# A change to a kernel

A Trainium2 kernel in raw Bass. Each change is traced through the code before it is run; then its result is given, and at the end why.

## The inputs

The reference program's inputs, by name, type and shape:

~~~text
L0_attn_x: float32 [2, 1024, 128]
L0_attn_Wq: float32 [512, 128]
L0_attn_Wk: float32 [512, 128]
L0_attn_Wv: float32 [1024, 128]
L0_attn_Wa: float32 [1024, 128]
L0_attn_ba: float32 [1024]
L0_attn_Wb: float32 [8, 128]
L0_attn_bb: float32 [8]
L0_attn_Wg: float32 [1024, 128]
L0_attn_Wo: float32 [128, 1024]
L0_attn_qc_w: float32 [512, 1, 4]
L0_attn_qc_b: float32 [512]
L0_attn_kc_w: float32 [512, 1, 4]
L0_attn_kc_b: float32 [512]
L0_attn_vc_w: float32 [1024, 1, 4]
L0_attn_vc_b: float32 [1024]
L0_attn_ln_w: float32 [128]
L0_attn_ln_b: float32 [128]
L0_ffn_router_w: float32 [8, 128]
L0_ffn_w1: float32 [128, 1536]
L0_ffn_w2: float32 [1536, 128]
L1_attn_w_kv_down: float32 [128, 128]
L1_attn_w_kv_up: float32 [128, 2048]
L1_attn_w_q: float32 [128, 1024]
L1_attn_w_out: float32 [1024, 128]
L1_ffn_W_router: float32 [128, 8]
L1_ffn_b_router: float32 [8]
L1_ffn_W1: float32 [8, 128, 512]
L1_ffn_b1: float32 [8, 512]
L1_ffn_W2: float32 [8, 512, 128]
L1_ffn_b2: float32 [8, 128]
~~~

## The kernel

This version passes the check below. Parts that the changes do not touch are left out, as marked.

~~~python
from contextlib import ExitStack
import concourse.bass as bass
from concourse import mybir
F32 = mybir.dt.float32
BF16 = mybir.dt.bfloat16
I32, U32 = mybir.dt.int32, mybir.dt.uint32
ALU = mybir.AluOpType
ACT = mybir.ActivationFunctionType
AX = mybir.AxisListType
P = 128
B, T, C = 2, 1024, 128
NT = B * T // P
H, DK, DV, TAPS = 8, 64, 128, 4
G = H * DK // P
# ... lines 15 to 17 left out
NC = TS // CH
BK = 4
NB = CH // BK
# ... lines 21 to 26 left out
        self.order = self.items(slots)
# ... lines 28 to 37 left out
    def kept(self, count):
        f, n = divmod(count, len(self.order))
        if f >= NS:
            f, n = NS - 1, count - (NS - 1) * len(self.order)
        filled = self.order * f + self.order_of(f)[:n]
        vector = filled[-1] in self.by_vector
        return vector, sum((item in self.by_vector) == vector for item in filled)
class Chain:
    def __init__(self, engine, semaphore):
        self.engine, self.semaphore, self.count = engine, semaphore, 0
    def step(self, instruction):
        self.count += 1
        instruction.then_inc(self.semaphore, 1)
        self.engine.wait_ge(self.semaphore, self.count)
def stage_end(nc, sems):
    numbers = sorted(s.num for s in sems)
    first = [n for n in numbers if n - 1 not in numbers]
    last = [n for n in numbers if n + 1 not in numbers]
    for lo, hi in zip(first, last):
        nc.gpsimd.sem_clear(range(lo, hi + 1))
    nc.all_engine_barrier()
def make_constants(nc, pool, made, cst):
    ch = Chain(pool, made)
    select = nc.gpsimd.affine_select
    for name, value in (("ident", 1.0), ("centre", 1.0 / P - 1.0)):
        fill = 0.0 if name == "ident" else 1.0 / P
        ch.step(nc.gpsimd.memset(cst[name][:, :], value))
        ch.step(select(out=cst[name][:, :], in_=cst[name][:, :], pattern=[[-1, P]], compare_op=ALU.is_equal,
                       fill=fill, base=0, channel_multiplier=1))
# ... lines 67 to 75 left out
    for part in range(2):
# ... lines 77 to 93 left out
        ch.step(select(out=v, in_=v, pattern=[[-2 * BK, G]], compare_op=ALU.is_ge, fill=0.0, base=0,
                       channel_multiplier=1))
        ch.step(select(out=v, in_=v, pattern=[[2 * BK, G]], compare_op=ALU.is_ge, fill=0.0, base=2 * BK - 1,
                       channel_multiplier=-1))
    ch.step(nc.gpsimd.memset(cst["above_diag"][:, :], 0.0))
    ch.step(select(out=cst["above_diag"][:, :], in_=cst["above_diag"][:, :], pattern=[[-1, P]],
                   compare_op=ALU.is_ge, fill=-1e30, base=0, channel_multiplier=1))
    ch.step(nc.gpsimd.memset(cst["lower"][:, :, :], 1.0))
    ch.step(select(out=cst["lower"][:, :, :], in_=cst["lower"][:, :, :], pattern=[[1, NE], [-1, NE]],
                   compare_op=ALU.is_gt, fill=0.0, base=0, channel_multiplier=0))
    ch.step(nc.gpsimd.memset(cst["ident16"][:, :], 1.0))
    ch.step(select(out=cst["ident16"][:, :], in_=cst["ident16"][:, :], pattern=[[-1, P]],
                   compare_op=ALU.is_equal, fill=0.0, base=0, channel_multiplier=1))
def delta_attention(nc, cst, ps, d, res):
    with ExitStack() as ctx:
        def sb(name, shape, dt=F32):
            return ctx.enter_context(nc.sbuf_tensor(name, shape, dt))
# ... lines 111 to 115 left out
        N = B * TS
        HALF = 4 * N
        PAD = LOOK + 1
        xT = sb("xT", [P, B, PAD + T])
# ... lines 120 to 158 left out
                def _(pool):
                    nc.gpsimd.memset(xT[:, :, 0:PAD], 0.0)
                    nc.gpsimd.memset(res[:, 0, :], 0.0)
                    make_constants(nc, pool, cst_made, cst)
                    nc.gpsimd.memset(mt[:, :, :, :, :], 0.0)
# ... lines 164 to 196 left out
        sq = sb("sq", [P, H * N])
# ... lines 198 to 209 left out
        S = {n: sem("a_" + n) for n in names.split()}
# ... lines 211 to 215 left out
        dve_chain, pool_chain = sem("a_dve_chain"), sem("a_pool_chain")
# ... lines 217 to 232 left out
        BANKS = (3, 6, 7)
# ... lines 234 to 390 left out
        tt, ts, stt = nc.vector.tensor_tensor, nc.vector.tensor_scalar, nc.vector.scalar_tensor_tensor
# ... lines 392 to 459 left out
        def pool_prepare(pool, ring, f, nx, part, after=None):
# ... lines 461 to 559 left out
            def _(sp):
                sp_spread_rates(sp, only_pre, 0, 0)
                sp_store_ends(sp, only_pre, 0, 0)
                sp.wait_ge(S["ends_stored"], 16)
                sp.wait_ge(load_late, 16 * 2)
            @block.scalar
            def _(act):
                for item in only_pre.order:
                    act_item(act, only_pre, 0, 0, item)
                for half in range(2):
                    act_diagonal(act, 0, 0, half)
                act.wait_ge(w_ready[0], 1)
                nc.scalar.copy(kt[:, 0, :], first_products[:, 2 * P:3 * P]).then_inc(wt_kept[0], 1)
# ... lines 573 to 629 left out
                def turn(cc, b, i):
                    pe.wait_ge(w_ready[b], NB * cc + i + 1)
                    if turned:
                        pe.wait_ge(*turned[-1])
                    pe.transpose(ps[:, 2, 0:P], w[:, b, :, :, :].rearrange("p i h s -> p (i h s)"),
                                 cst["ident"][:, :]).then_inc(wt_ready[b], 1)
                    turned.append((wt_kept[b], NB * cc + i + 1))
# ... lines 637 to 814 left out
        E = {n: sem("a_end_" + n) for n in ends_of}
        with nc.Block() as block:
            @block.tensor
            def _(pe):
# ... lines 819 to 824 left out
                of = o[:, 1, :, :, :].rearrange("p h b t -> p (h b t)")
                for k in range(2):
                    pe.matmul(ps[:, k, :], lhsT=cst["centre"][:, :], rhs=of[:, k * HALF:(k + 1) * HALF], start=True,
                              stop=True).then_inc(E["centred"], 1)
# ... lines 829 to 834 left out
                pe.wait_ge(E["squared"], 2)
# ... lines 836 to 842 left out
            def _(act):
                def norm(k, values):
                    act.wait_ge(E["scaled"], 2 * k + 2)
                    nc.scalar.activation(values, values, ACT.Identity, bias=ln_b[:, 0:1], scale=ln_w[:, 0:1]).then_inc(
                        E["normed"], 1)
                for k in range(2):
                    part = slice(k * HALF, (k + 1) * HALF)
                    act.wait_ge(E["centred"], k + 1)
                    nc.scalar.activation(sq_last[:, part], ps[:, k, :], ACT.Square).then_inc(E["squared"], 1)
                    nc.scalar.copy(cs_last[:, part], ps[:, k, :])
                act.wait_ge(E["var_done"], 1)
                nc.scalar.copy(var_rows[:, :], ps[:, 4, 0:PART]).then_inc(E["var_kept"], 1)
                norm(0, cs[:, :])
                for k in range(2):
                    act.wait_ge(E["gate_done"], k + 1)
                    nc.scalar.activation(gate_last[:, k * HALF:(k + 1) * HALF], ps[:, 2 + k, :], ACT.Tanh, scale=0.5).then_inc(
# ... lines 859 to 861 left out
            def _(pool):
                ch = Chain(pool, pool_chain)
                pool_rstd(pool, ch, both, 0)
# ... lines 865 to 875 left out
            def _(dve):
                def scale(values, factors):
                    for k in range(2):
                        part = slice(k * HALF, (k + 1) * HALF)
                        nc.vector.tensor_tensor(values[:, part], values[:, part], factors[:, part], ALU.mult).then_inc(
                            E["scaled"], 1)
# ... lines 882 to 887 left out
                def add(n):
                    dve.wait_ge(E["out_done"], n + 1)
                    tile = res[:, NS - 1 + n:NS + n, :]
                    nc.vector.tensor_tensor(tile, tile, ps[:, 6 + n, 0:C].unsqueeze(1), ALU.add)
                scale(cs, sq)
                gating(0, cs, gate)
                add(0)
                dve.wait_ge(S["rstd_in"], 16)
                scale(cs_last, sq_last)
                dve.wait_ge(E["gate_kept"], 2)
# ... lines 898 to 1168 stand in the diff
def softmax_attention(nc, ctx, cst, ps, weights, xT, yT, blank):
    HD = AH * AD
    wdown, wq, wkv = weights
    with ExitStack() as own:
        def sb(n, shape, dt=F32):
            return own.enter_context(nc.sbuf_tensor("b_" + n, shape, dt))
        def sem(n):
            return ctx.enter_context(nc.semaphore("b_" + n))
# ... lines 1177 to 1181 left out
        nmax, total, inv = sb("nmax", [P, 2, 4]), sb("total", [P, 2, 4]), sb("inv", [P, 2, 4])
# ... lines 1183 to 1189 left out
        s_done, max_done, exp_done, recip_done, spread_done, t_done, t_kept_a, t_kept_v, o_done, recip_kept, y_done = (
            sem(n) for n in ("s_done", "max_done", "exp_done", "recip_done", "spread_done", "t_done", "t_kept_a",
# ... lines 1192 to 1199 left out
        def tiles(w, long):
# ... lines 1201 to 1204 left out
        def chunks(w):
            out = []
            for long in (False, True):
                n = 2 * tiles(w, long)
                for c in range((n + 3) // 4):
                    out.append((long, 4 * c, min(4 * c + 4, n), (1, 3, 0, 2)[c] if long else 4 + c))
            return out
        CHUNKS = 5
        by_scalar = (False, True, False, True, False)
        def kept_chunk(w, c):
            count = sum(x == by_scalar[c] for x in by_scalar)
# ... lines 1216 to 1219 left out
        ROUND = [("q", 0), ("v", 0), ("q", 1), ("q", 2), ("v", 1), ("q", 3), ("k", 0), ("v", 2), ("k", 1), ("k", 2),
# ... lines 1221 to 1227 left out
        def kept_until(hp, n):
            mine = ROUND[:n]
            done = sum(p[0] == "v" for p in mine)
            return 8 * hp + len(mine) - done, 4 * hp + done
        with nc.Block() as block:
            @block.tensor
            def _(pe):
                def project(hp, bank, piece):
                    kind, m = piece
# ... lines 1237 to 1242 left out
                    else:
                        for t in range(4):
                            n = 4 * m + t
                            mm = pe.matmul(bank[:, t * P:(t + 1) * P], lhsT=latT[:, n * P:(n + 1) * P],
                                           rhs=wkv[:, HD + hp * P:HD + (hp + 1) * P], start=True, stop=True,
                                           skip_group_check=True)
# ... lines 1249 to 1451 left out
BLOCKS = TOP * NT // HALVES + NE - 1
STRETCH = NE * SLOTS + NE * P
ROW = C + 1
J = F1 // P
DOWN = F1 + J + C
def sparse_experts(nc, ctx, cst, ps, wout, yT, res, xT, weights, loads, blank, out):
    w1, w2, wr, br = weights
    GT, PARTS = 4, NT // 4
    PG, K, AHEAD = PARTS // HALVES, HALVES * BLOCKS, 8
    LOWEST = -3.0e38
    x_dram, y_dram = blank
    with ExitStack() as own:
        def sb(n, shape, dt=F32):
            return own.enter_context(nc.sbuf_tensor("s_" + n, shape, dt))
# ... lines 1466 to 1469 left out
        S = {n: ctx.enter_context(nc.semaphore("s_" + n)) for n in names}
# ... lines 1471 to 1474 left out
        before, ones = sb("before", [P, P]), sb("ones", [P, P])
        count_i, count = sb("count_i", [P, BLOCKS], I32), sb("count", [P, BLOCKS])
        small_i, region, order = sb("small_i", [P, 2, NE], I32), sb("region", [P, NE]), sb("order", [P, NE])
        place = sb("place", [P, GT, TOP, NT // GT, 1], I32)
        total, mean, var, std = (sb(n, [P, NT]) for n in ("total", "mean", "var", "std"))
        sq = sb("sq", [P, NT, C])
        score, hit, first, second = (sb(n, [P, GT, NE]) for n in ("score", "hit", "first", "second"))
        best = sb("best", [P, NT, TOP])
        where = sb("where", [P, GT])
        chosen = sb("chosen", [P, PARTS, TOP, GT, NE])
# ... lines 1485 to 1497 left out
        hT = sb("hT", [P, 2, J, P])
# ... lines 1499 to 1501 left out
        wide, square = [P, GT, C], [P, GT, NE]
        def of(x, s):
            return x[:, GT * s:GT * s + GT]
        def small(s):
            return ps[:, 1, 0:256] if s == PARTS - 1 else ps[:, 6 + s % 2, 0:256]
        def hidden(k, j):
            return ps[:, 6 + k % 2, j * P:(j + 1) * P] if j < J - 1 else ps[:, 2 + k % 2, 0:P]
# ... lines 1509 to 1512 left out
        with nc.Block() as block:
# ... lines 1514 to 1679 left out
                def squares(s):
                    act.wait_ge(S["centred"], s + 1)
                    nc.scalar.activation(of(sq, s), of(res, s), ACT.Square).then_inc(S["squared"], 1)
                def root(s):
                    act.wait_ge(S["summed"], s + 1)
                    nc.scalar.activation(of(std, s), of(var, s), ACT.Sqrt, bias=cst["eps"][:, 0:1], scale=1.0 / C).then_inc(
                        S["rooted"], 1)
                def keep_x(s):
                    act.wait_ge(S["turned"], s + 1)
                    nc.scalar.copy(xT[:, s * GT * P:(s + 1) * GT * P], ps[:, 4 + s % 2, :]).then_inc(S["xT_kept"], 1)
                    for w in range(TOP):
                        nc.scalar.copy(row[:, :, w, s, 0:C], of(res, s)).then_inc(S["row_kept"], 1)
# ... lines 1692 to 1728 left out
            def _(dve):
# ... lines 1730 to 1734 left out
                def centre(s, done):
                    ch.step(reduce(of(total, s), of(res, s), axis=AX.X, op=ALU.add))
                    ch.step(ts(of(mean, s), of(total, s), 1.0 / C, None, ALU.mult))
                    tt(of(res, s), of(res, s), of(mean, s).unsqueeze(2).to_broadcast(wide), ALU.subtract).then_inc(S[done], 1)
                def variance(s, squared, done):
                    dve.wait_ge(S[squared], s + 1)
                    reduce(of(var, s), of(sq, s), axis=AX.X, op=ALU.add).then_inc(S[done], 1)
                def scale(s, rooted, done):
                    dve.wait_ge(S[rooted], s + 1)
                    ch.step(nc.vector.reciprocal(of(std, s), of(std, s)))
                    tt(of(res, s), of(res, s), of(std, s).unsqueeze(2).to_broadcast(wide), ALU.mult).then_inc(S[done], 1)
# ... lines 1746 to 1820 left out
                def keep_y(k):
# ... lines 1822 to 1824 left out
                    tt(yb[:, k % AHEAD, :], ps[:, k % 2, 0:C], w2s[:, k % 3, F1 + J:DOWN], ALU.add).then_inc(S["y_kept"], 1)
                def share_out():
                    dve.wait_ge(S["exp_done"], 1)
# ... lines 1828 to 1834 left out
                def mix_part(s):
                    dve.wait_ge(yl_in[s], 16)
                    for w in range(TOP):
                        for n in range(GT * s, GT * s + GT):
                            last = nc.vector.scalar_tensor_tensor(out=res[:, n, :], in0=yl[:, n, w, :], scalar=share[:, w, n:n + 1],
# ... lines 1840 to 1852 left out
                dve.wait_ge(S["wr_in"], 16 * len(loads[0]))
# ... lines 1854 to 1893 left out
                        mix(n)
                keep_y(K - 1)
                finish(0, PARTS - PG)
                for s in range(PARTS - PG, PARTS):
                    mix_part(s)
                    centre(s, "out_centred")
                    if s > PARTS - PG:
                        variance(s - 1, "out_squared", "out_summed")
# ... lines 1902 to 1908 stand in the diff
        def sb(name, shape, dt=F32):
            return ctx.enter_context(nc.sbuf_tensor(name, shape, dt))
        ps = ctx.enter_context(nc.psum_tensor("ps", [P, 8, 512], F32))
        cst = {"ident": sb("ident", [P, P]), "centre": sb("centre", [P, P]), "mean_col": sb("mean_col", [P, 1]), "minus_half": sb("minus_half", [P, H]), "mean_rows": sb("mean_rows", [P, 32]),
               "head_sum": sb("head_sum", [P, 32]), "head_masks": sb("head_masks", [P, 2, P]), "eps": sb("eps", [P, 1]),
               "pair_rows": sb("pair_rows", [P, G]), "lower": sb("lower", [P, NE, NE]),
               "above_diag": sb("above_diag", [P, P], BF16),
               "ident16": sb("ident16", [P, P], BF16)}
        stream = sb("stream", [P, 1 + NT, C])
# ... lines 1918 to 1940 stand in the diff
        x_dram = nc.dram_tensor("slots_dram", (rows_sent, ROW), F32).ap()
        y_dram = nc.dram_tensor("out_rows_dram", (TOP * NT * P + rows_sent, C), F32).ap()
        softmax_attention(nc, ctx, cst, ps, (wdown, wq, wkv), xT, yT, (fill, zero, x_dram))
        w1, w2, wr = sb("f1_w1", [C, NE * F1]), sb("f1_w2", [P, NE * DOWN]), sb("f1_wr", [C, NE])
        br = sb("f1_br", [P, NE])
        route_pairs = [(wr[:, :], d["f1_wr"]), (br[:, :], d["f1_br"].partition_broadcast(P))]
        down = w2[:, :].rearrange("p (e f) -> p e f", e=NE)
        f1_pairs = [(w1[:, :].rearrange("c (e f) -> c e f", e=NE), d["f1_w1"]),
# ... lines 1949 to 1984 left out
~~~

## The check

Each version is built for the chip and then run in the instruction-level simulator with its race detector on. The run must end, and the outputs must be finite and agree with the reference within bounds. A version can fail by a data race, a semaphore race, a deadlock, NaN or inf, wrong values, a read of memory that it has not written, or a refusal by the build. The simulator fills memory that was never written with NaN and refuses most reads of bytes that still belong to an earlier tile.

## Change 1, to the kernel above

~~~diff
--- before.py
+++ after.py
@@ -898,271 +898,302 @@
                 gating(1, cs_last, gate_last)
                 add(1)
         stage_end(nc, every + list(E.values()))
-def layer_norm(nc, ctx, cst, ps, res, xT, name, loads=(), arrived=(), out=None):
-    GT = 4
-    groups = range(NT // GT)
+NE = 8
+TOP = 2
+F0_WIDTHS = [128] * 4 + [256] * 4
+def first_experts(nc, ctx, cst, ps, res, xT, weights, loads):
+    w1, w2, wr = weights
+    GT, PARTS, RING = 4, NT // 4, 4
+    LOWEST = -3.0e38
+    tiles = [w // P for w in F0_WIDTHS]
+    first = [sum(tiles[:e]) for e in range(NE + 1)]
+    total_tiles, last = first[NE], NE * PARTS - 1
+    KINDS = "VAG"
     with ExitStack() as own:
         def sb(n, shape, dt=F32):
-            return own.enter_context(nc.sbuf_tensor(f"{name}_{n}", shape, dt))
-        total, mean, var, std = (sb(n, [P, NT]) for n in ("total", "mean", "var", "std"))
-        sq = sb("sq", [P, NT, C])
-        centred, squared, summed, rooted, done, turned, stored, chain = (
-            ctx.enter_context(nc.semaphore(f"{name}_{n}")) for n in
-            ("centred", "squared", "summed", "rooted", "done", "turned", "stored", "chain"))
-        wide = [P, GT, C]
-        def of(x, g):
-            return x[:, GT * g:GT * g + GT]
+            return own.enter_context(nc.sbuf_tensor("e_" + n, shape, dt))
+        names = ("order_made wr_in w_in late_in centred0 squared0 summed0 rooted0 inverted0 done0 turned0 kept0 logits scored weighed "
+                 "centred1 squared1 summed1 rooted1 inverted1 done1 turned1 kept1 up relu_done rect_v rect_a rect_g down added "
+                 "chain pool_chain").split()
+        S = {n: ctx.enter_context(nc.semaphore("e_" + n)) for n in names}
+        order_i, order = sb("order_i", [P, NE], I32), sb("order", [P, NE])
+        total, mean, var, std = (sb(n, [P, 2, NT]) for n in ("total", "mean", "var", "std"))
+        sq = sb("sq", [P, 2, GT, C])
+        score, left, hit = sb("score", [P, GT, NE]), sb("left", [P, GT, NE]), sb("hit", [P, GT, NE])
+        chosen = sb("chosen", [P, 2, GT, NE])
+        best, where = sb("best", [P, GT]), sb("where", [P, GT])
+        comb = sb("comb", [P, NT, NE])
+        relu = sb("relu", [P, RING, 512])
+        hT = sb("hT", [P, 2, 2, 512])
+        wide, square = [P, GT, C], [P, GT, NE]
+        def of(x, s):
+            return x[:, GT * s:GT * s + GT]
+        def chunks(E):
+            s, e = divmod(E, NE)
+            return [(m, s * total_tiles + m) for m in range(first[e], first[e + 1])]
+        def until(E):
+            return E // NE * total_tiles + first[E % NE + 1]
+        def kind(M):
+            return KINDS[M % 3]
+        def kept(k, count):
+            return sum(kind(M) == k for M in range(count))
+        def rect_of(k):
+            return S["rect_" + k.lower()]
+        def place(E, m):
+            return hT[:, E % 2, m - first[E % NE], :]
         with nc.Block() as block:
             @block.sync
             def _(sp):
-                for semaphore, pairs in loads:
+                for semaphore, pairs in zip(("wr_in", "w_in", "late_in"), loads):
                     for dst, src in pairs:
-                        sp.dma_start(dst, src).then_inc(semaphore, 16)
-                for semaphore, transfers in arrived:
-                    sp.wait_ge(semaphore, 16 * transfers)
-                if out is not None:
-                    for g in groups:
-                        sp.wait_ge(done, g + 1)
-                        sp.dma_start(of(out, g), of(res, g)).then_inc(stored, 16)
-                    sp.wait_ge(stored, 16 * len(groups))
+                        sp.dma_start(dst, src).then_inc(S[semaphore], 16)
+                sp.wait_ge(S["late_in"], 16 * len(loads[2]))
+            @block.tensor
+            def _(pe):
+                def turn(s, k):
+                    pe.wait_ge(S[f"done{k}"], s + 1)
+                    if k == 1 and s < PARTS - 1:
+                        pe.wait_ge(S["kept0"], s + 2)
+                    if k == 1 and s:
+                        pe.wait_ge(S["kept1"], s)
+                    if k == 0 and s >= 2:
+                        pe.wait_ge(S["kept1"], s - 1)
+                    for t in range(GT):
+                        mm = pe.transpose(ps[:, 6, t * P:(t + 1) * P], res[:, GT * s + t, :], cst["ident"][:, :])
+                    mm.then_inc(S[f"turned{k}"], 1)
+                def logit(s):
+                    pe.wait_ge(S["kept0"], s + 1)
+                    if s == 0:
+                        pe.wait_ge(S["wr_in"], 16 * len(loads[0]))
+                    for t in range(GT):
+                        n = GT * s + t
+                        mm = pe.matmul(ps[:, 7, t * NE:(t + 1) * NE], lhsT=xT[:, n * P:(n + 1) * P], rhs=wr[:, :], start=True,
+                                       stop=True, skip_group_check=True)
+                    mm.then_inc(S["logits"], 1)
+                def up(E):
+                    s = E // NE
+                    pe.wait_ge(S["kept0"], s + 1)
+                    if E == 0:
+                        pe.wait_ge(S["w_in"], 16 * len(loads[1]))
+                    for m, M in chunks(E):
+                        if M >= 4:
+                            if kind(M - 4) == "V":
+                                pe.wait_ge(S["rect_v"], kept("V", M - 3))
+                            else:
+                                pe.wait_ge(S["relu_done"], M - 3)
+                        pe.matmul(ps[:, M % 4, :], lhsT=w1[:, m * P:(m + 1) * P], rhs=xT[:, s * 512:(s + 1) * 512], start=True,
+                                  stop=True).then_inc(S["up"], 1)
+                def down(E):
+                    e = E % NE
+                    for k in KINDS:
+                        if kept(k, until(E)):
+                            pe.wait_ge(rect_of(k), kept(k, until(E)))
+                    if E >= 2:
+                        pe.wait_ge(S["added"], GT * (E - 1))
+                    for t in range(GT):
+                        for j in range(tiles[e]):
+                            mm = pe.matmul(ps[:, 4 + E % 2, t * P:(t + 1) * P], lhsT=hT[:, E % 2, j, t * P:(t + 1) * P],
+                                           rhs=w2[:, first[e] + j, :], start=(j == 0), stop=(j == tiles[e] - 1),
+                                           skip_group_check=True)
+                    mm.then_inc(S["down"], 1)
+                turn(0, 0)
+                logit(0)
+                up(0)
+                for E in range(last + 1):
+                    s, e = divmod(E, NE)
+                    if E < last:
+                        up(E + 1)
+                    down(E)
+                    if e == 3 and s + 1 < PARTS:
+                        turn(s + 1, 0)
+                    if e == 4 and s + 1 < PARTS:
+                        logit(s + 1)
+                    if e == 6 and s:
+                        turn(s - 1, 1)
+                turn(PARTS - 1, 1)
+            @block.scalar
+            def _(act):
+                def squares(s, k):
+                    act.wait_ge(S[f"centred{k}"], s + 1)
+                    if s or k:
+                        act.wait_ge(S[f"summed{k}"], s)
+                    nc.scalar.activation(sq[:, k, :, :], of(res, s), ACT.Square).then_inc(S[f"squared{k}"], 1)
+                def root(s, k):
+                    act.wait_ge(S[f"summed{k}"], s + 1)
+                    nc.scalar.activation(of(std[:, k], s), of(var[:, k], s), ACT.Sqrt, bias=cst["eps"][:, 0:1],
+                                         scale=1.0 / C).then_inc(S[f"rooted{k}"], 1)
+                def keep_x(s, k):
+                    act.wait_ge(S[f"turned{k}"], s + 1)
+                    if k:
+                        act.wait_ge(S["down"], NE * (s + 1))
+                    nc.scalar.copy(xT[:, s * GT * P:(s + 1) * GT * P], ps[:, 6, :]).then_inc(S[f"kept{k}"], 1)
+                def sigmoid(s):
+                    act.wait_ge(S["logits"], s + 1)
+                    if s:
+                        act.wait_ge(S["weighed"], s)
+                    nc.scalar.activation(score[:, :, :], ps[:, 7, 0:GT * NE].rearrange("p (t e) -> p t e", t=GT),
+                                         ACT.Sigmoid).then_inc(S["scored"], 1)
+                def rectify(E):
+                    for m, M in chunks(E):
+                        act.wait_ge(S["up"], M + 1)
+                        if M >= RING:
+                            act.wait_ge(rect_of(kind(M - RING)), kept(kind(M - RING), M - RING + 1))
+                        nc.scalar.activation(relu[:, M % RING, :], ps[:, M % 4, :], ACT.Relu).then_inc(S["relu_done"], 1)
+                        if kind(M) == "A":
+                            act.wait_ge(S["relu_done"], M + 1)
+                            if E >= 2:
+                                act.wait_ge(S["down"], E - 1)
+                            nc.scalar.activation(place(E, m), relu[:, M % RING, :], ACT.Square).then_inc(S["rect_a"], 1)
+                squares(0, 0)
+                root(0, 0)
+                keep_x(0, 0)
+                sigmoid(0)
+                rectify(0)
+                for E in range(last + 1):
+                    s, e = divmod(E, NE)
+                    if E < last:
+                        rectify(E + 1)
+                    if s + 1 < PARTS:
+                        if e == 1:
+                            squares(s + 1, 0)
+                        if e == 2:
+                            root(s + 1, 0)
+                        if e == 4:
+                            keep_x(s + 1, 0)
+                    if s:
+                        if e == 4:
+                            squares(s - 1, 1)
+                        if e == 5:
+                            root(s - 1, 1)
+                        if e == 7:
+                            keep_x(s - 1, 1)
+                    if e == 5 and s + 1 < PARTS:
+                        sigmoid(s + 1)
+                squares(PARTS - 1, 1)
+                root(PARTS - 1, 1)
+                keep_x(PARTS - 1, 1)
+            @block.gpsimd
+            def _(pool):
+                def scale(s, k):
+                    pool.wait_ge(S[f"inverted{k}"], s + 1)
+                    nc.gpsimd.tensor_tensor(of(res, s), of(res, s), of(std[:, k], s).unsqueeze(2).to_broadcast(wide),
+                                            ALU.mult).then_inc(S[f"done{k}"], 1)
+                def rectify(E):
+                    for m, M in chunks(E):
+                        if kind(M) == "G":
+                            pool.wait_ge(S["relu_done"], M + 1)
+                            if E >= 2:
+                                pool.wait_ge(S["down"], E - 1)
+                            nc.gpsimd.tensor_tensor(place(E, m), relu[:, M % RING, :], relu[:, M % RING, :], ALU.mult).then_inc(
+                                S["rect_g"], 1)
+                ch = Chain(pool, S["pool_chain"])
+                ch.step(nc.gpsimd.iota(order_i[:, :], pattern=[[-1, NE]], base=NE, channel_multiplier=0))
+                nc.gpsimd.tensor_copy(order[:, :], order_i[:, :]).then_inc(S["order_made"], 1)
+                rectify(0)
+                for E in range(last + 1):
+                    s, e = divmod(E, NE)
+                    if E < last:
+                        rectify(E + 1)
+                    if e == 2 and s + 1 < PARTS:
+                        scale(s + 1, 0)
+                    if e == 5 and s:
+                        scale(s - 1, 1)
             @block.vector
             def _(dve):
-                ch = Chain(dve, chain)
-                for g in groups:
-                    ch.step(nc.vector.tensor_reduce(of(total, g), of(res, g), axis=AX.X, op=ALU.add))
-                    ch.step(nc.vector.tensor_scalar(of(mean, g), of(total, g), 1.0 / C, None, ALU.mult))
-                    nc.vector.tensor_tensor(of(res, g), of(res, g), of(mean, g).unsqueeze(2).to_broadcast(wide),
-                                            ALU.subtract).then_inc(centred, 1)
-                for g in groups:
-                    dve.wait_ge(squared, g + 1)
-                    nc.vector.tensor_reduce(of(var, g), of(sq, g), axis=AX.X, op=ALU.add).then_inc(summed, 1)
-                for g in groups:
-                    dve.wait_ge(rooted, g + 1)
-                    ch.step(nc.vector.reciprocal(of(std, g), of(std, g)))
-                    nc.vector.tensor_tensor(of(res, g), of(res, g), of(std, g).unsqueeze(2).to_broadcast(wide),
-                                            ALU.mult).then_inc(done, 1)
-            @block.scalar
-            def _(act):
-                for g in groups:
-                    act.wait_ge(centred, g + 1)
-                    nc.scalar.activation(of(sq, g), of(res, g), ACT.Square).then_inc(squared, 1)
-                for g in groups:
-                    act.wait_ge(summed, g + 1)
-                    nc.scalar.activation(of(std, g), of(var, g), ACT.Sqrt, bias=cst["eps"][:, 0:1], scale=1.0 / C).then_inc(
-                        rooted, 1)
-                if xT is not None:
-                    for g in groups:
-                        act.wait_ge(turned, g + 1)
-                        nc.scalar.copy(xT[:, g * GT * P:(g + 1) * GT * P], ps[:, g, :])
-            @block.tensor
-            def _(pe):
-                if xT is not None:
-                    for g in groups:
-                        pe.wait_ge(done, g + 1)
-                        for t in range(GT):
-                            mm = pe.transpose(ps[:, g, t * P:(t + 1) * P], res[:, GT * g + t, :], cst["ident"][:, :])
-                        mm.then_inc(turned, 1)
-NE = 8
-TOP = 2
-def route(nc, ctx, cst, ps, xT, wr, bias, comb, name):
-    with ExitStack() as own:
-        def sb(n, shape):
-            return own.enter_context(nc.sbuf_tensor(f"{name}_{n}", shape, F32))
-        score, shifted, part = sb("score", [P, NT, NE]), sb("shifted", [P, NT, NE]), sb("part", [P, NT, NE])
-        above, equal = sb("above", [P, NT, NE, NE]), sb("equal", [P, NT, NE, NE])
-        rank, total = sb("rank", [P, NT, NE]), sb("total", [P, NT])
-        logits, scored, shift_done, exp_done, chain = (ctx.enter_context(nc.semaphore(f"{name}_{n}")) for n in
-                                                       ("logits", "scored", "shift_done", "exp_done", "chain"))
-        out = ps[:, 7, 0:NT * NE].rearrange("p (n e) -> p n e", n=NT)
-        square = [P, NT, NE, NE]
-        with nc.Block() as block:
-            @block.tensor
-            def _(pe):
-                for n in range(NT):
-                    mm = pe.matmul(out[:, n, :], lhsT=xT[:, n * P:(n + 1) * P], rhs=wr[:, :], start=True, stop=True,
-                                   skip_group_check=True)
-                mm.then_inc(logits, 1)
-            @block.scalar
-            def _(act):
-                if bias is None:
-                    act.wait_ge(logits, 1)
-                    nc.scalar.activation(score[:, :, :], out, ACT.Sigmoid).then_inc(scored, 1)
-                else:
-                    act.wait_ge(shift_done, 1)
-                    nc.scalar.activation(part[:, :, :], shifted[:, :, :], ACT.Exp).then_inc(exp_done, 1)
-            @block.vector
-            def _(dve):
-                ch = Chain(dve, chain)
-                if bias is None:
-                    dve.wait_ge(scored, 1)
-                    value = score
-                else:
-                    dve.wait_ge(logits, 1)
-                    ch.step(nc.vector.tensor_tensor(score[:, :, :], out, bias[:, :].unsqueeze(1).to_broadcast([P, NT, NE]), ALU.add))
-                    ch.step(nc.vector.tensor_reduce(total[:, :], score[:, :, :], axis=AX.X, op=ALU.max))
-                    nc.vector.tensor_tensor(shifted[:, :, :], score[:, :, :], total[:, :].unsqueeze(2).to_broadcast([P, NT, NE]),
-                                            ALU.subtract).then_inc(shift_done, 1)
-                    value = part
-                other = score[:, :, :].unsqueeze(2).to_broadcast(square)
-                mine = score[:, :, :].unsqueeze(3).to_broadcast(square)
-                nc.vector.tensor_tensor(above[:, :, :, :], other, mine, ALU.is_gt)
-                ch.step(nc.vector.tensor_tensor(equal[:, :, :, :], other, mine, ALU.is_equal))
-                ch.step(nc.vector.tensor_tensor(equal[:, :, :, :], equal[:, :, :, :],
-                                                cst["lower"][:, :, :].unsqueeze(1).to_broadcast(square), ALU.mult))
-                ch.step(nc.vector.tensor_tensor(above[:, :, :, :], above[:, :, :, :], equal[:, :, :, :], ALU.add))
-                ch.step(nc.vector.tensor_reduce(rank[:, :, :], above[:, :, :, :], axis=AX.X, op=ALU.add))
-                ch.step(nc.vector.tensor_scalar(rank[:, :, :], rank[:, :, :], TOP - 0.5, None, ALU.is_lt))
-                if bias is not None:
-                    dve.wait_ge(exp_done, 1)
-                ch.step(nc.vector.tensor_tensor(comb[:, :, :], rank[:, :, :], value[:, :, :], ALU.mult))
-                ch.step(nc.vector.tensor_reduce(total[:, :], comb[:, :, :], axis=AX.X, op=ALU.add))
-                if bias is None:
-                    ch.step(nc.vector.tensor_scalar(total[:, :], total[:, :], 1e-20, None, ALU.add))
-                ch.step(nc.vector.reciprocal(total[:, :], total[:, :]))
-                ch.step(nc.vector.tensor_tensor(comb[:, :, :], comb[:, :, :], total[:, :].unsqueeze(2).to_broadcast([P, NT, NE]),
-                                                ALU.mult))
-def experts(nc, ctx, cst, ps, xT, res, comb, w1, w2, widths, b1, b2, name):
-    tiles = [w // P for w in widths]
-    first = [sum(tiles[:e]) for e in range(NE + 1)]
-    most = max(tiles)
-    QT = 4
-    PASSES = 2
-    with ExitStack() as own:
-        def sb(n, shape):
-            return own.enter_context(nc.sbuf_tensor(f"{name}_{n}", shape, F32))
-        hT = sb("hT", [P, 2, most, 512])
-        relu = sb("relu", [P, 2, 512])
-        acc = sb("acc", [P, QT, C])
-        now = sb("now", [P, PASSES, QT, NE])
-        nowT = sb("nowT", [NE, QT, P])
-        sems = {n: ctx.enter_context(nc.semaphore(f"{name}_{n}")) for n in
-                "up rect_a rect_v relu_done kept_v down added start turned turned_kept bias_done chain".split()}
-        total = first[NE]
-        squared = b1 is None
-        with nc.Fori(0, NT // QT // PASSES) as it:
-            def part(s):
-                return PASSES * it + s
-            def hidden(E):
-                s, e = divmod(E, NE)
-                return [(m, s * total + m) for m in range(first[e], first[e + 1])]
-            def hidden_until(E):
-                return E // NE * total + first[E % NE + 1]
-            with nc.Block() as block:
-                @block.tensor
-                def _(pe):
-                    def up(E):
-                        for m, M in hidden(E):
-                            if M >= 4:
-                                if squared:
-                                    pe.wait_ge(sems["rect_v"], M - 3)
-                                else:
-                                    pe.wait_ge(sems["rect_v" if m % 2 else "rect_a"], (M - 4) // 2 + 1)
-                            pe.matmul(ps[:, m % 4, :], lhsT=w1[:, m * P:(m + 1) * P], rhs=xT[:, bass.ts(part(E // NE), 512)],
-                                      start=True, stop=True).then_inc(sems["up"], 1)
-                    def down(E):
-                        e = E % NE
-                        if squared:
-                            pe.wait_ge(sems["rect_v"], hidden_until(E))
-                        else:
-                            pe.wait_ge(sems["rect_a"], (hidden_until(E) + 1) // 2)
-                            pe.wait_ge(sems["rect_v"], hidden_until(E) // 2)
-                        if E >= 2:
-                            pe.wait_ge(sems["added"], QT * (E - 1))
-                        for t in range(QT):
-                            for j in range(tiles[e]):
-                                mm = pe.matmul(ps[:, 4 + e % 2, t * P:(t + 1) * P], lhsT=hT[:, e % 2, j, t * P:(t + 1) * P],
-                                               rhs=w2[:, first[e] + j, :], start=(j == 0), stop=(j == tiles[e] - 1),
-                                               skip_group_check=True)
-                        mm.then_inc(sems["down"], 1)
-                    def bias(s):
-                        pe.wait_ge(sems["start"], 1)
-                        for t in range(QT):
-                            mm = pe.transpose(ps[0:NE, 6, t * P:(t + 1) * P], now[:, s, t, :], cst["ident"][:, :])
-                        mm.then_inc(sems["turned"], 1)
-                        pe.wait_ge(sems["turned_kept"], s + 1)
-                        for t in range(QT):
-                            mm = pe.matmul(ps[:, 7, t * P:(t + 1) * P], lhsT=nowT[:, t, :], rhs=b2[:, :], start=True, stop=True,
-                                           skip_group_check=True)
-                        mm.then_inc(sems["bias_done"], 1)
-                    up(0)
-                    if not squared:
-                        bias(0)
-                    for E in range(PASSES * NE):
-                        if E + 1 < PASSES * NE:
-                            up(E + 1)
-                            if (E + 1) % NE == 0 and not squared:
-                                bias((E + 1) // NE)
-                        down(E)
-                def place(e, m):
-                    return hT[:, e % 2, m - first[e], :]
-                @block.scalar
-                def _(act):
-                    for E in range(PASSES * NE):
-                        e = E % NE
-                        if e == 0 and not squared:
-                            act.wait_ge(sems["turned"], E // NE + 1)
-                            nc.scalar.copy(nowT[:, :, :], ps[0:NE, 6, :].rearrange("p (t e) -> p t e", t=QT)).then_inc(
-                                sems["turned_kept"], 1)
-                        for m, M in hidden(E):
-                            if squared:
-                                act.wait_ge(sems["up"], M + 1)
-                                if M >= 2:
-                                    act.wait_ge(sems["rect_v"], M - 1)
-                                nc.scalar.activation(relu[:, m % 2, :], ps[:, m % 4, :], ACT.Relu).then_inc(sems["relu_done"], 1)
-                            elif m % 2 == 0:
-                                act.wait_ge(sems["up"], M + 1)
-                                if E >= 2:
-                                    act.wait_ge(sems["down"], E - 1)
-                                nc.scalar.activation(place(e, m), ps[:, m % 4, :], ACT.Relu, bias=b1[:, m:m + 1]).then_inc(
-                                    sems["rect_a"], 1)
-                @block.vector
-                def _(dve):
-                    ch = Chain(dve, sems["chain"])
-                    def rectify(E):
-                        e = E % NE
-                        for m, M in hidden(E):
-                            if not squared and m % 2 == 0:
-                                continue
+                ch = Chain(dve, S["chain"])
+                tt, ts, reduce = nc.vector.tensor_tensor, nc.vector.tensor_scalar, nc.vector.tensor_reduce
+                def centre(s, k):
+                    if k:
+                        dve.wait_ge(S["added"], GT * NE * (s + 1))
+                    ch.step(reduce(of(total[:, k], s), of(res, s), axis=AX.X, op=ALU.add))
+                    ch.step(ts(of(mean[:, k], s), of(total[:, k], s), 1.0 / C, None, ALU.mult))
+                    tt(of(res, s), of(res, s), of(mean[:, k], s).unsqueeze(2).to_broadcast(wide), ALU.subtract).then_inc(
+                        S[f"centred{k}"], 1)
+                def variance(s, k):
+                    dve.wait_ge(S[f"squared{k}"], s + 1)
+                    reduce(of(var[:, k], s), sq[:, k, :, :], axis=AX.X, op=ALU.add).then_inc(S[f"summed{k}"], 1)
+                def invert(s, k):
+                    dve.wait_ge(S[f"rooted{k}"], s + 1)
+                    nc.vector.reciprocal(of(std[:, k], s), of(std[:, k], s)).then_inc(S[f"inverted{k}"], 1)
+                def scale(s, k):
+                    dve.wait_ge(S[f"inverted{k}"], s + 1)
+                    tt(of(res, s), of(res, s), of(std[:, k], s).unsqueeze(2).to_broadcast(wide), ALU.mult).then_inc(
+                        S[f"done{k}"], 1)
+                def pick(values, mine):
+                    ch.step(reduce(best[:, :], values, axis=AX.X, op=ALU.max))
+                    ch.step(tt(hit[:, :, :], values, best[:, :].unsqueeze(2).to_broadcast(square), ALU.is_equal))
+                    ch.step(tt(hit[:, :, :], hit[:, :, :], order[:, :].unsqueeze(1).to_broadcast(square), ALU.mult))
+                    ch.step(reduce(where[:, :], hit[:, :, :], axis=AX.X, op=ALU.max))
+                    ch.step(tt(mine, hit[:, :, :], where[:, :].unsqueeze(2).to_broadcast(square), ALU.is_equal))
+                def choose(s):
+                    dve.wait_ge(S["scored"], s + 1)
+                    if s == 0:
+                        dve.wait_ge(S["order_made"], 1)
+                    pick(score[:, :, :], chosen[:, 0, :, :])
+                    ch.step(nc.vector.scalar_tensor_tensor(out=left[:, :, :], in0=chosen[:, 0, :, :], scalar=LOWEST,
+                                                           in1=score[:, :, :], op0=ALU.mult, op1=ALU.add))
+                    pick(left[:, :, :], chosen[:, 1, :, :])
+                def weigh(s):
+                    cb = of(comb, s)
+                    ch.step(tt(hit[:, :, :], chosen[:, 0, :, :], chosen[:, 1, :, :], ALU.add))
+                    ch.step(tt(cb, hit[:, :, :], score[:, :, :], ALU.mult))
+                    ch.step(reduce(best[:, :], cb, axis=AX.X, op=ALU.add))
+                    ch.step(ts(best[:, :], best[:, :], 1e-20, None, ALU.add))
+                    ch.step(nc.vector.reciprocal(best[:, :], best[:, :]))
+                    ch.step(tt(cb, cb, best[:, :].unsqueeze(2).to_broadcast(square), ALU.mult))
+                    nc.vector.memset(where[:, :], 0.0).then_inc(S["weighed"], 1)
+                def rectify(E):
+                    for m, M in chunks(E):
+                        if kind(M) == "V":
                             if E >= 2:
-                                dve.wait_ge(sems["down"], E - 1)
-                            if squared:
-                                dve.wait_ge(sems["relu_done"], M + 1)
-                                nc.vector.tensor_tensor(place(e, m), ps[:, m % 4, :], relu[:, m % 2, :], ALU.mult).then_inc(
-                                    sems["rect_v"], 1)
-                            else:
-                                dve.wait_ge(sems["up"], M + 1)
-                                nc.vector.tensor_scalar(place(e, m), ps[:, m % 4, :], b1[:, m:m + 1], 0.0, ALU.add,
-                                                        ALU.max).then_inc(sems["rect_v"], 1)
-                    def begin(s):
-                        mine = res[:, bass.ts(part(s), QT), :]
-                        if squared:
-                            ch.step(nc.vector.tensor_copy(acc[:, :, :], mine))
-                        else:
-                            dve.wait_ge(sems["bias_done"], s + 1)
-                            ch.step(nc.vector.tensor_tensor(acc[:, :, :], mine, ps[:, 7, :].rearrange("p (t c) -> p t c", t=QT),
-                                                            ALU.add))
-                    nc.vector.tensor_copy(now[:, :, :, :], comb[:, bass.ts(it, PASSES * QT), :].rearrange(
-                        "p (s t) e -> p s t e", s=PASSES)).then_inc(sems["start"], 1)
-                    dve.wait_ge(sems["start"], 1)
-                    rectify(0)
-                    begin(0)
-                    for E in range(PASSES * NE):
-                        s, e = divmod(E, NE)
-                        if E + 1 < PASSES * NE:
-                            rectify(E + 1)
-                        dve.wait_ge(sems["down"], E + 1)
-                        if E >= 1:
-                            dve.wait_ge(sems["added"], QT * E)
-                        for t in range(QT):
-                            nc.vector.scalar_tensor_tensor(out=acc[:, t, :], in0=ps[:, 4 + e % 2, t * P:(t + 1) * P],
-                                                           scalar=now[:, s, t, e:e + 1], in1=acc[:, t, :], op0=ALU.mult,
-                                                           op1=ALU.add).then_inc(sems["added"], 1)
-                        if e == NE - 1:
-                            dve.wait_ge(sems["added"], QT * (E + 1))
-                            ch.step(nc.vector.tensor_copy(res[:, bass.ts(part(s), QT), :], acc[:, :, :]))
-                            if s + 1 < PASSES:
-                                begin(s + 1)
-            stage_end(nc, list(sems.values()))
+                                dve.wait_ge(S["down"], E - 1)
+                            dve.wait_ge(S["relu_done"], M + 1)
+                            tt(place(E, m), ps[:, M % 4, :], relu[:, M % RING, :], ALU.mult).then_inc(S["rect_v"], 1)
+                def add(E):
+                    s, e = divmod(E, NE)
+                    dve.wait_ge(S["down"], E + 1)
+                    if E:
+                        dve.wait_ge(S["added"], GT * E)
+                    for t in range(GT):
+                        n = GT * s + t
+                        nc.vector.scalar_tensor_tensor(out=res[:, n, :], in0=ps[:, 4 + E % 2, t * P:(t + 1) * P],
+                                                       scalar=comb[:, n, e:e + 1], in1=res[:, n, :], op0=ALU.mult,
+                                                       op1=ALU.add).then_inc(S["added"], 1)
+                centre(0, 0)
+                variance(0, 0)
+                invert(0, 0)
+                scale(0, 0)
+                choose(0)
+                weigh(0)
+                rectify(0)
+                for E in range(last + 1):
+                    s, e = divmod(E, NE)
+                    if E < last:
+                        rectify(E + 1)
+                    add(E)
+                    if s + 1 < PARTS:
+                        if e == 0:
+                            centre(s + 1, 0)
+                        if e == 1:
+                            variance(s + 1, 0)
+                        if e == 2:
+                            invert(s + 1, 0)
+                        if e == 6:
+                            choose(s + 1)
+                        if e == 7:
+                            weigh(s + 1)
+                    if s:
+                        if e == 3:
+                            centre(s - 1, 1)
+                        if e == 4:
+                            variance(s - 1, 1)
+                        if e == 5:
+                            invert(s - 1, 1)
+                centre(PARTS - 1, 1)
+                variance(PARTS - 1, 1)
+                invert(PARTS - 1, 1)
+                scale(PARTS - 1, 1)
+        stage_end(nc, list(S.values()))
 AH, AD = 16, 64
 NP = AH // 2
 TT = T // P
@@ -1902,7 +1933,6 @@
                         scale(s - 1, "out_rooted", "out_done")
                 variance(PARTS - 1, "out_squared", "out_summed")
                 scale(PARTS - 1, "out_rooted", "out_done")
-F0_WIDTHS = [128] * 4 + [256] * 4
 F1_WIDTHS = [F1] * NE
 def program(nc, d, out):
     with ExitStack() as ctx:
@@ -1918,23 +1948,17 @@
         res = stream[:, 1:, :]
         delta_attention(nc, cst, ps, d, stream)
         xT = sb("xTn", [C, B * T])
-        comb = sb("comb", [P, NT, NE])
         HD = AH * AD
         wdown, wout = sb("wdown", [C, P]), sb("wout", [P, NP, C])
         wq, wkv = sb("wq", [C, HD]), sb("wkv", [P, 2 * HD])
-        f0_loaded, attention_loaded, f1_loaded = (ctx.enter_context(nc.semaphore(n)) for n in
-                                                  ("f0_loaded", "attention_loaded", "f1_loaded"))
         with ExitStack() as own:
             ff = sum(F0_WIDTHS)
             w1, w2, wr = (own.enter_context(nc.sbuf_tensor(n, shape, F32)) for n, shape in
                           (("f0_w1", [C, ff]), ("f0_w2", [P, ff // P, C]), ("f0_wr", [C, NE])))
-            layer_norm(nc, ctx, cst, ps, res, xT, "n0", arrived=[(f0_loaded, 3)], loads=[
-                (f0_loaded, [(wr[:, :], d["f0_wr"]), (w1[:, :], d["f0_w1"]), (w2[:, :, :], d["f0_w2"])]),
-                (attention_loaded, [(wdown[:, :], d["w_kv_down"]), (wq[:, 0:HD], d["w_q"]), (wkv[:, 0:2 * HD], d["w_kv_up"]),
-                                    (wout[:, :, :], d["w_out"])])])
-            route(nc, ctx, cst, ps, xT, wr, None, comb, "r0")
-            experts(nc, ctx, cst, ps, xT, res, comb, w1, w2, F0_WIDTHS, None, None, "f0")
-        layer_norm(nc, ctx, cst, ps, res, xT, "n1", arrived=[(attention_loaded, 4)])
+            first_experts(nc, ctx, cst, ps, res, xT, (w1, w2, wr), (
+                [(wr[:, :], d["f0_wr"])], [(w1[:, :], d["f0_w1"]), (w2[:, :, :], d["f0_w2"])],
+                [(wdown[:, :], d["w_kv_down"]), (wq[:, 0:HD], d["w_q"]), (wkv[:, 0:2 * HD], d["w_kv_up"]),
+                 (wout[:, :, :], d["w_out"])]))
         yT = sb("b_yT", [P, NP, B * T])
         rows_sent = HALVES * STRETCH
         fill, zero = sb("fill", [P, rows_sent // P], I32), sb("zero", [P, C])
~~~

### Trace

1. Hunks.
- Hunk 1 replaces `layer_norm`, `route` and `experts` by `first_experts`: one unrolled block; SBUF `sq [P,2,GT,C]`, `relu` ring of 4, `hT [P,2,2,512]`, `comb`, `order`; banks 0-3 (up), 4-5 (down), 6 (turns), 7 (logits); the `e_` semaphores; its own `stage_end`.
- Hunk 2 moves `F0_WIDTHS` up.
- Hunk 3 drops the global `comb` and three load semaphores and calls `first_experts`.

2. Constants. NT=16, PARTS=4, tiles=[1,1,1,1,2,2,2,2], first=[0,1,2,3,4,6,8,10,12], total_tiles=12, last=31, M runs 0..47, kind V for M=0,3,6,...

3. Removed waits. `arrived=[(f0_loaded, 3)]` becomes `wr_in >= 16` in `logit(0)` and `w_in >= 32` in `up(0)`; the latter is the full count of both DMAs and covers `w2` in the later `down`. `attention_loaded` becomes `sp.wait_ge(S["late_in"], 64)` inside the block. GpSimd operands (`res`, `std`, `relu`, `hT`, `order_i`, `order`) are all SBUF, so legal.

4. Banks 0-3. `up` for M=4 waits `rect_v >= kept("V",1)=1`, the VectorE read of bank 0, itself behind `relu_done >= 1`. M=5 waits `relu_done >= 2`. M=7 waits `kept("V",4)=2`. M=47 (M-4=43, kind A) waits `relu_done >= 44`. Every reader of the bank has finished.

5. Ring `relu`. M=4 waits `rect_v >= 1`, M=5 `rect_a >= kept("A",2)=1`, M=6 `rect_g >= kept("G",3)=1`. Each is the single SBUF reader of that slot.

6. `hT` and banks 4-5. Writers of `place(E, m)` wait `down >= E-1`, the completion of `down(E-2)`. `down(4)` waits all kinds up to `until(4)=6`, two each. `down(E)` waits `added >= 4(E-1)`, the end of `add(E-2)`. With `start=(j == 0)`, each t group ends before the next starts, so the bank-wide clearing of written-bits touches only finished columns.

7. Bank 6. TensorE order: turn(0,0); E=3 turn(1,0); E=11 turn(2,0); E=14 turn(0,1); E=19 turn(3,0); E=22 turn(1,1); E=30 turn(2,1); turn(3,1). Can a turn overwrite an uncopied one?
- turn(1,0): `logit(0)` already waited `kept0 >= 1`.
- turn(2,0): `logit(1)` waited `kept0 >= 2`. Its own wait is `kept1 >= s-1 = 1`.
- turn(0,1): waits `kept0 >= 2`, while its predecessor turn(2,0) needs 3; `logit(2)` at E=12 waits `kept0 >= 3`, which closes it.
- turn(3,0): predecessor turn(0,1) needs `kept1 >= 1`; the code waits `kept1 >= 2`.
No overwrite, but the two `kept1` counts for k=0 are one higher than the predecessor needs. Step 8 follows them.

8. Is `kept1 >= 1` reachable at turn(2,0)? The line is `if k == 0 and s >= 2: pe.wait_ge(S["kept1"], s - 1)`. The call is `if e == 3 and s + 1 < PARTS: turn(s + 1, 0)`, which at E=11 (s=1, e=3) gives turn(2,0).
- `kept1` is raised only in `keep_x(s, 1)`: `.then_inc(S[f"kept{k}"], 1)`. The first such call is `if e == 7: keep_x(s - 1, 1)` at E=15.
- `keep_x(0,1)` waits `turned1 >= 1` and `down >= NE*1 = 8`.
- `turned1` is raised only by `mm.then_inc(S[f"turned{k}"], 1)` in turn(0,1), issued by `if e == 6 and s: turn(s - 1, 1)` at E=14, after the wait at E=11 in the TensorE stream.
The Trainium skill, "PSUM — Partial Sum Buffer", states that matmuls start and complete in program order, and "TensorE: Matmul & The Clock Gate" states that only weight loads are pulled ahead. A transpose is a matmul, so turn(0,1) cannot pass the wait. No leftover value helps: the `e_kept1` semaphore is cleared only at `stage_end` and has no other printed increment. TensorE waits on ScalarE, which waits on TensorE: a cycle on every schedule.

9. Does the run reach E=11? An earlier stall is tested.
- E=0..2: VectorE centre(1,0) at E=0; ScalarE squares(1,0) at E=1 waits `centred0 >= 2`, `summed0 >= 1`; variance(1,0) at E=1; root(1,0) at E=2; invert at E=2; GpSimd scale(1,0) at E=2 raises `done0` to 2, after VectorE's scale(0,0) raised it to 1 long before.
- E=3: TensorE runs up(4), down(3), turn(1,0). ScalarE needs `up` of E=5 in `rectify(5)` before keep_x(1,0); up(5) precedes `logit(1)` at E=4, so `kept0 >= 2` arrives.
- ScalarE rectify(6) at E=5 follows, with up(6) issued after `logit(1)`; sigmoid(1) waits `weighed >= 1`, given in the prologue.
- E=8..10 repeat this for part 2, so `done0` reaches 3 and TensorE arrives at the `kept1` wait.
After it, up(12) is done but down(12) and up(13) never issue; VectorE stops in `add(12)` or `rectify(13)`, ScalarE in `rectify(13)`.

10. Races before E=11?
- `xT`: keep_x(1,0) writes columns 512..1023, read by up(8) after `kept0 >= 2`.
- `res` part 0: transposes of turn(0,0) read it; `add(0)` waits `down >= 1`, a later matmul. Ordered.
- `res` part 1: squares reads before `squared0`, then variance, root, invert, GpSimd scale form a chain; `add(8)` follows `down(8)`, later than turn(1,0).
- Bank 7: `logit(1)` has no wait on `scored`; down(0..4) wait `rect_*`, and down(3) waits `added >= 8`, issued on VectorE after `choose(0)` waited `scored >= 1`. Closed through that chain.
- `score`: sigmoid(s) waits `weighed >= s`, raised by a memset issued after `Chain.step` waited for the last `tt`.
- `comb` part 1: weigh(1) at E=7 ends with a chained step before `add(8)`.
- `sq[:, 0]`: `summed0 >= s` guards the rewrite.
- `order`: `order_made >= 1` in choose(0); `hit`, `best`, `where`, `left`, `chosen` are written by chained steps before reads.
- `done0` has two incrementing engines, but GpSimd's increment needs `inverted0 >= 2`, which VectorE raises at E=2, behind add(0..2), which follow turn(0,0)'s wait. Unambiguous.

11. Routing values. `order` is 8,7,..,1, so `where` selects the lowest index among ties; `where >= 1` leaves one hit. `left` adds -3e38 to the first choice and stays finite. The top two match the old rank rule.

12. Build. SBUF: `relu` 8 KiB, `hT` 8 KiB, `sq` 4 KiB per partition, against an old `sq` of 8 KiB and old `hT` of 8 KiB; small growth. About 29 new semaphores replace 8+5+12+8+3; the total cannot be formed because other lists are left out, but the printed count falls. `NE` in `make_masks` is a module global, resolved at call time.

13. Weighing. Steps 4-6 and 10 close every race candidate before E=11, and step 12 shows no refusal. Step 8 is certain on every schedule: turn(2,0) waits for `kept1 >= 1`, which depends on turn(0,1), three trips later on the same engine. The forecast is a deadlock at E=11, found by the build or by the simulator stopping.

Verdict before the run: it deadlocks (chance of passing: 2 in 100).

### Result

The version deadlocked.

~~~text
DeadlockException: Deadlock detected!
simulate(): machine quiescent with 14 timeline(s) still parked — deadlock:
  Core 0: ACT waits for PE, PE waits for ACT.
  Core 0: ACT is stuck at I-17937 (EventSemaphore, just before kernel.py:1041): e_up (Sem198) is 18 and must be >= 19. PE I-17517 (Matmult, kernel.py:984) would add 1, but comes 5 instructions after I-17511, where PE is stuck; 29 more instructions would add to it.
  Core 0: PE is stuck at I-17511 (Matmult, kernel.py:962): e_kept1 (Sem197) is 0 and must be >= 1. ACT I-17975 (TensorCopy, kernel.py:1029) would add 1, but comes 26 instructions after I-17937, where ACT is stuck; 3 more instructions would add to it.
  Core 0: PL is stuck at I-18131 (EventSemaphore, just before kernel.py:1087): e_relu_done (Sem199) is 18 and must be >= 21. ACT I-17938 (Activation, kernel.py:1041) would add 1, but comes 1 instruction after I-17937, where ACT is stuck; 29 more instructions would add to it.
  Core 0: DVE is stuck at I-18368 (TensorTensor, kernel.py:1151)
~~~

## Trying a fix

Step 8 found it: e_kept1 is 0 where PE, in turn(2,0), needs 1; ACT waits for e_up 19, M=18 of rectify(13). The VectorE entry is cut. By step 7's order, turn(3,0)'s count of 2 would also deadlock. The wait must ask s - 2, starting at s = 3.

~~~diff
--- before.py
+++ after.py
@@ -957,6 +957,6 @@
                     if k == 1 and s:
                         pe.wait_ge(S["kept1"], s)
-                    if k == 0 and s >= 2:
-                        pe.wait_ge(S["kept1"], s - 1)
+                    if k == 0 and s >= 3:
+                        pe.wait_ge(S["kept1"], s - 2)
                     for t in range(GT):
                         mm = pe.transpose(ps[:, 6, t * P:(t + 1) * P], res[:, GT * s + t, :], cst["ident"][:, :])
~~~

turn(2,0) overwrites only turn(1,0), whose copy logit(1) awaited. turn(3,0) at E=19 waits for kept1 >= 1, raised by keep_x(0,1) at E=15 after turn(0,1) at E=14. Bank 6 stays guarded and no count or space grows. The code after E=11 has not run: the two incrementers of done1 and the rewrites of xT read as ordered, but a hidden race or wrong value remains the risk. Chance of passing: 88 in 100.

The patched version passed the check.

The run confirms that neither bank 6 wait now closes a cycle and that none of the risks in the forecast showed under the check; nothing was run on a chip. The patch cures the fault without added order: `turn(3, 0)` still waits for the copy of `turn(0, 1)`. It gives up no overlap and no part of the change. The count 2 at `turn(3, 0)` was never run alone, so its deadlock rests on the code.

## Why change 1 failed

A wait cannot be met by an increment that depends on a later instruction of the waiting engine. The rule comes from the code and the message. Before the change, each call of `layer_norm` with an `xT` turned each group once, into a bank of its own, `ps[:, g, ...]`, so the turns of one call reused no bank.

A chip would hang too: the Trainium skill, "Debugging Trainium Hangs", names an unsatisfiable set of semaphore waits as a cause of hangs.

The trace in hindsight. The forecast before the first run was right, and step 8 decided it. Step 9 placed ScalarE in `rectify(13)`, as the message shows.

Step 12 is false in "About 29 new semaphores": `names` holds 32, against 36 removed, so the fall stands.

The result settles two doubts. The simulator, not the build, found the cycle. VectorE stopped on the TensorTensor of line 1151, the `tt` in `rectify(13)` for M=18, which precedes `add(12)`.

Step 7 also flagged `kept1 >= 2` in `turn(3, 0)`. By the code that wait needs `turn(1, 1)` at E=22, so it would have been a second cycle at E=19, hidden by the first.

To carry over. When interleaved passes share one buffer, such as a PSUM bank, list the writes to it in the engine's issue order. Then check that the copy of the preceding write is awaited before each write, by its own wait or through an earlier one, and that no wait counts an increment that depends on an instruction issued later on the waiting engine.
